# A change to a kernel

A Trainium2 kernel in raw Bass for eight cores. Each change is traced through the code before it is run; then its result is given, and at the end why.

## The inputs

From the reference program:

~~~python
kernel_name = 'mk_seq_postln_d1_jaxref_1024_ce3937'
def setup_inputs(seed: int = 0):
    np.random.seed(seed)
    _w = jnp.asarray
    def _L0_attn_setup():
        import jax, jax.numpy as jnp
        import numpy as np
        HEADS = 16
        NUM_CHUNKS = 8
        key = jax.random.key(seed)
        ks = jax.random.split(key, 6)
        B, T, C = (4, 4096, 1024)
        s = 1.0 / np.sqrt(C)
        x = jax.random.normal(ks[0], (B, T, C), jnp.float32)
        Wqkv = jax.random.normal(ks[1], (3 * C, C), jnp.float32) * s
        Wout = jax.random.normal(ks[2], (C, C), jnp.float32) * s
        bout = jnp.zeros((C,), jnp.float32)
        Wl1 = jax.random.normal(ks[3], (64, 1), jnp.float32)
        bl1 = jnp.zeros((64,), jnp.float32)
        Wl2 = jax.random.normal(ks[4], (HEADS, 64), jnp.float32) * 0.125
        bl2 = jnp.zeros((HEADS,), jnp.float32)
        return dict(x=x, Wqkv=Wqkv, Wout=Wout, bout=bout, Wl1=Wl1, bl1=bl1, Wl2=Wl2, bl2=bl2)
    _L0_attn_in = _L0_attn_setup()
    def _L0_ffn_setup():
        import jax, jax.numpy as jnp
        import numpy as np
        E = 8
        key = jax.random.key(seed)
        k0, k1, k2, k3 = jax.random.split(key, 4)
        B, S, H, F = (4, 4096, 1024, 4096)
        x = jax.random.normal(k0, (B, S, H), jnp.float32)
        Wr = jax.random.normal(k1, (E, H), jnp.float32) * 0.02
        W1 = jax.random.normal(k2, (E, H, F), jnp.float32) * 0.02
        b1 = jnp.zeros((E, F), jnp.float32)
        W2 = jax.random.normal(k3, (E, F, H), jnp.float32) * 0.02
        b2 = jnp.zeros((E, H), jnp.float32)
        return {'x': x, 'Wr': Wr, 'W1': W1, 'b1': b1, 'W2': W2, 'b2': b2}
    _L0_ffn_in = _L0_ffn_setup()
    _d = {
        "L0_attn_x": _L0_attn_in["x"],
        "L0_attn_Wqkv": _L0_attn_in["Wqkv"],
        "L0_attn_Wout": _L0_attn_in["Wout"],
        "L0_attn_bout": _L0_attn_in["bout"],
        "L0_attn_Wl1": _L0_attn_in["Wl1"],
        "L0_attn_bl1": _L0_attn_in["bl1"],
        "L0_attn_Wl2": _L0_attn_in["Wl2"],
        "L0_attn_bl2": _L0_attn_in["bl2"],
        "L0_ffn_Wr": _L0_ffn_in["Wr"],
        "L0_ffn_W1": _L0_ffn_in["W1"],
        "L0_ffn_b1": _L0_ffn_in["b1"],
        "L0_ffn_W2": _L0_ffn_in["W2"],
        "L0_ffn_b2": _L0_ffn_in["b2"],
    }
    _x0 = _d["L0_attn_x"]
    _d["L0_attn_x"] = jax.random.normal(jax.random.fold_in(jax.random.key(seed), 1), (8, 2048, 1024), dtype=_x0.dtype)
    del _x0
    return _d
~~~

## The kernel

This version passes the check below. Parts that the changes do not touch are left out, as marked.

~~~python
import numpy as np
import ml_dtypes
import concourse.bass as bass
import concourse.mybir as mybir
from concourse.bass_utils import run_bass_kernel_spmd
F32 = mybir.dt.float32
BF16 = mybir.dt.bfloat16
I32 = mybir.dt.int32
AF = mybir.ActivationFunctionType
ALU = mybir.AluOpType
AX = mybir.AxisListType
T = 2048
C = 1024
H = 16
FF = 4096
NE = 8
EPS = 1e-5
MAGIC = 0x5F1FFFF9
K1 = 0.703952253
K2 = 2.38924456
NP = 32
NU = 64
NT = 16
HS = 68
SEM_NAMES = (
    "cst", "lc", "c_id", "bout_in", "b2_in", "pos", "iota", "logpos", "h1", "small",
    "lam_mm", "lam", "lam0", "lsplit", "c_sel", "warm", "x0c", "l0_mm", "l0_out", "v1_mm", "v1_out", "ln_set",
    "tr_mm", "tr_out", "b6_mm", "b6_out", "b7_mm", "b7_out", "sc_mm", "av_mm", "av_out",
    "mx", "ex", "rc", "psc", "xb", "bn", "mv", "lnv", "rs", "nw", "nrm", "nrmb",
    "h_mm", "gelu", "y_mm", "z2", "rt_mm", "rt_sb", "rtt_mm", "rsm", "rex", "p7", "nmr",
    "x1t0", "x1t1", "x1id", "xb2", "bn2", "mv2", "lnv2", "rs2", "nrm2",
) + tuple(f"wq{j}" for j in range(8)) + tuple(f"wk{j}" for j in range(8)) \
  + tuple(f"wv{n}" for n in range(4)) + tuple(f"wo{n}" for n in range(4)) \
  + tuple(f"xt{b}{n}" for b in range(2) for n in range(4)) \
  + tuple(f"xs{n}" for n in range(2)) \
  + tuple(f"xr_in{i}" for i in range(6)) + tuple(f"z_st{i}" for i in range(6)) \
  + tuple(f"w1img{i}" for i in range(4)) + tuple(f"w2img{i}" for i in range(8)) \
  + tuple(f"w1_in{i}" for i in range(4)) + tuple(f"w2_in{i}" for i in range(8)) \
  + tuple(f"x1_in{i}" for i in range(2)) + tuple(f"out{i}" for i in range(4))
WO_HS = [21 + 2 * w for w in range(16)] + [53, 57, 59, 61, 63, 64, 65, 66]
WO_BY_HS = {i: w for w, i in enumerate(WO_HS)}
LN1_HS = [WO_HS[2 * t + 1] + 1 for t in range(12)]
LN1_BY_HS = {i: t for t, i in enumerate(LN1_HS)}
Z1_STEP = {(i + 1) // 2: t for t, i in enumerate(LN1_HS[:11])}
X1_DMA = 9
X1_STEP = {(i + 1) // 2 + 1: t for t, i in enumerate(LN1_HS[:X1_DMA])}
X1_BY_HS = {66: 9, 67: 10}
SLOT = [(t + 2) % 6 for t in range(NT)]
TURN = [SLOT[:t].count(SLOT[t]) for t in range(NT)]
def x_chunk_at(i):
    s, r = divmod(i - 2, 16)
    return (s + 1, r // 2) if 1 <= s <= 2 and r in (0, 2, 4, 6) else None
TR_USERS = []
B6_USERS = []
B7_USERS = []
for i in range(HS):
    g, odd = divmod(i, 2)
    if i >= 4:
        TR_USERS.append(("t", i - 4))
    if not odd:
        if g < NP:
            B6_USERS.append(("q", g))
            B7_USERS += [("l", g), ("k", g)] if g else [("k", g)]
    else:
        if g == 0:
            B6_USERS.append(("v", 0))
        if 0 < g < NP - 1:
            B6_USERS.append(("v", g + 1))
    if i in WO_BY_HS:
        B7_USERS.append(("wo", WO_BY_HS[i]))
    if i in X1_BY_HS:
        TR_USERS.append(("x1", X1_BY_HS[i]))
B7_USERS += [("wo", w) for w in range(24, 32)]
TR_USERS += [("x1", t) for t in range(11, 16)]
TR_AT = {b: n + 1 for n, b in enumerate(TR_USERS)}
B6_AT = {b: n + 1 for n, b in enumerate(B6_USERS)}
B7_AT = {b: n + 1 for n, b in enumerate(B7_USERS)}
def build_nc():
    nc = bass.Bass("TRN2", target_bir_lowering=False, dynamic_dma_scratch_size=16384)
    x_d = nc.dram_tensor("x", [T, C], F32, kind="ExternalInput")
    xt_d = nc.dram_tensor("xt", [4, 128, 4096], F32, kind="ExternalInput")
    wqk_d = nc.dram_tensor("wqk", [16, 128, 1024], F32, kind="ExternalInput")
    wv_d = nc.dram_tensor("wv", [4, 128, 2048], F32, kind="ExternalInput")
    wo_d = nc.dram_tensor("wo", [4, 128, 2048], F32, kind="ExternalInput")
    bout_d = nc.dram_tensor("bout", [C], F32, kind="ExternalInput")
    cst_d = nc.dram_tensor("cst", [128, 160], F32, kind="ExternalInput")
    lc_d = nc.dram_tensor("lc", [128, 88], F32, kind="ExternalInput")
    w1_d = nc.dram_tensor("w1", [C, FF], F32, kind="ExternalInput")
    w2_d = nc.dram_tensor("w2", [FF, C], F32, kind="ExternalInput")
    b2_d = nc.dram_tensor("b2", [C], F32, kind="ExternalInput")
    out_d = nc.dram_tensor("out", [T, C], F32, kind="ExternalOutput")
    w1img_d = nc.dram_tensor("w1img", [128, 32768], BF16, kind="Internal")
    w2img_d = nc.dram_tensor("w2img", [128, 32768], BF16, kind="Internal")
    z1_d = nc.dram_tensor("z1d", [T, C], F32, kind="Internal")
# ... lines 95 to 98 left out
    sel_d = nc.inline_tensor(sel_np.reshape(128, 1024), name="csel")
    ident_bf_d = nc.inline_tensor(np.eye(128, dtype=ml_dtypes.bfloat16), name="cidbf")
    A = nc.alloc_sbuf_tensor
# ... lines 102 to 121 left out
    wqkvT = A("wqkvT", [128, 24576], BF16)
# ... lines 123 to 140 left out
    sel = at("sel", [128, 1024], BF16, offset=a_w2 + 24576)
# ... lines 142 to 144 left out
    xring = at("xring", [128, 4096], F32, offset=a_w1f)
    h1 = at("h1", [64, 2048], F32, offset=a_x1T)
    lamrow = at("lamrow", [16, 2048], F32, offset=a_x1T + 8192)
    iota = at("iota_sb", [64, 512], F32, offset=a_x1T + 16384)
    lc = at("lc_sb", [128, 88], F32, offset=a_x1T + 18432)
    lmid = at("lmid", [16, 2048], BF16, offset=a_x1T + 24576)
    wl1col, bl1col, bl2col = lc[0:64, 16:17], lc[0:64, 17:18], lc[0:16, 18:19]
    identf = cst[:, 32:160]
    sc_ps = nc.alloc_psum_tensor("sc_ps", [128, 2048], F32)
    tr_ps = nc.alloc_psum_tensor("tr_ps", [128, 1024], BF16)
    av_ps = nc.alloc_psum_tensor("av_ps", [128, 512], F32)
    b6_ps = nc.alloc_psum_tensor("b6_ps", [128, 512], F32)
    b7_ps = nc.alloc_psum_tensor("b7_ps", [128, 512], F32)
    y_ps = (tr_ps[:, :].bitcast(F32), av_ps[:, :], b6_ps[:, :], b7_ps[:, :])
    sem = {s: nc.alloc_semaphore(name=s) for s in SEM_NAMES}
    def ap(t, row, np_, p0, c0, *dims):
        return bass.AP(t, p0 * row + c0, [[row, np_], *[list(d) for d in dims]])
    def xa(t, jh=None):
        buf, o = (xring, SLOT[t] * 1024) if SLOT[t] < 4 else (xres, (SLOT[t] - 4) * 1024)
        if jh is None:
            return buf[:, o:o + 1024]
        return buf[:, o + jh * 512:o + jh * 512 + 512]
    def xf(t, jh=None):
        o = (t % 2) * 1024
        if jh is None:
            return xres[:, o:o + 1024]
        return xres[:, o + jh * 512:o + jh * 512 + 512]
    def rows(d, t):
        return bass.AP(d, t * 128 * 1024, [[1024, 128], [1, 1024]])
    W1_PLACE = (2, 0, 1)
    def w1_at(f, cc):
        fb, f8 = divmod(f, 8)
        if fb == 3:
            return w1f[:, cc * 1024 + f8 * 128:cc * 1024 + f8 * 128 + 128]
        o = W1_PLACE[fb] * 8192 + cc * 1024 + f8 * 128
        return w1r[:, o:o + 128]
    W2_PLACE = (0, 1, 2, 4, 5, 6, 7, 3)
    def w2_at(f, jh):
        o = W2_PLACE[f // 4] * 4096 + (f % 4) * 1024 + jh * 512
        return w2sb[:, o:o + 512]
    def sync_program(e):
        e.dma_start(lc[:, :], lc_d.ap()).then_inc(sem["lc"], 16)
        xs_load(e, 0)
        e.dma_start(sel[:, :], sel_d.ap()).then_inc(sem["c_sel"], 16)
        e.dma_start(identbf[:, :], ident_bf_d.ap()).then_inc(sem["c_id"], 16)
        e.dma_start(cst[:, :], cst_d.ap()).then_inc(sem["cst"], 16)
        for step in range(36):
            if step == 31:
                e.wait_ge(sem["b6_mm"], B6_AT[("v", 31)])
                w1_load(e, 0)
            if step == 5:
                e.wait_ge(sem["x0c"], 2)
            if 5 <= step < 11:
                e.wait_ge(sem["b7_out"], B7_AT[("k", step)])
                if step == 7:
                    e.dma_start(bbc[:, :], bass.AP(bout_d, 0, [[0, 128], [1, 1024]])).then_inc(sem["bout_in"], 16)
                xa_load(e, step - 5)
            if step in Z1_STEP:
                z1_store(e, Z1_STEP[step])
            if step in X1_STEP:
                x1_dma(e, X1_STEP[step])
            if step - 3 in Z1_STEP and Z1_STEP[step - 3] + 6 < NT:
                xa_load(e, Z1_STEP[step - 3] + 6)
            if step == 31:
                e.wait_ge(sem["b7_mm"], B7_AT[("k", 31)])
                w1_load(e, 1)
                w1_load(e, 2)
        for t in range(11, 14):
            z1_store(e, t)
        e.wait_ge(sem["nrmb"], 2)
        for t in range(10, 14):
            e.wait_ge(sem[f"z_st{SLOT[t]}"], 16 * (TURN[t] + 1))
        e.wait_ge(sem["w1img3"], 128)
        e.dma_start(w1f[:, :], bass.AP(w1img_d, 3 * 8192, [[32768, 128], [1, 8192]])).then_inc(sem["w1_in3"], 16)
        z1_store(e, 14)
        e.wait_ge(sem["b7_mm"], B7_AT[("wo", 31)])
        for n in range(3, 7):
            w2_load(e, n)
        z1_store(e, 15)
        e.wait_ge(sem["xb"], 16)
        e.dma_start(bbc[:, :], bass.AP(b2_d, 0, [[0, 128], [1, 1024]])).then_inc(sem["b2_in"], 16)
        e.wait_ge(sem["tr_mm"], TR_AT[("x1", 15)])
        w2_load(e, 7)
        for t in range(2):
            e.wait_ge(sem["nrmb"], 3 + t)
            e.wait_ge(sem[f"z_st{SLOT[14 + t]}"], 16 * (TURN[14 + t] + 1))
            e.dma_start(xf(t), rows(z1_d, t)).then_inc(sem[f"x1_in{t}"], 16)
        for t in range(NT):
            for jh in range(2):
                e.wait_ge(sem["nrm2"], 2 * t + jh + 1)
                e.dma_start(bass.AP(out_d, t * 128 * 1024 + jh * 512, [[1024, 128], [1, 512]]),
                            xf(t, jh)).then_inc(sem[f"out{2 * (t % 2) + jh}"], 16)
            if t + 2 < NT:
                e.wait_ge(sem[f"out{2 * (t % 2)}"], 16 * (t // 2 + 1))
                e.wait_ge(sem[f"out{2 * (t % 2) + 1}"], 16 * (t // 2 + 1))
                e.dma_start(xf(t), rows(z1_d, t + 2)).then_inc(sem[f"x1_in{t % 2}"], 16)
        for n in range(4):
            e.wait_ge(sem[f"out{n}"], 128)
        e.nop()
    def xs_load(e, n):
        e.dma_start(xring[:, n * 1024:n * 1024 + 1024],
                    bass.AP(xt_d, n * 1024, [[4096, 128], [1, 1024]])).then_inc(sem[f"xs{n}"], 16)
    def x1_dma(e, t):
        s, tt = divmod(t, 4)
        e.wait_ge(sem["nrm"], t + 1)
        e.dma_start_transpose(ap(x1T, 16384, 128, 0, s * 4096 + tt * 128, (512, 8), (1, 128)),
                              x1bf[:, (t % 2) * 1024:(t % 2) * 1024 + 1024]).then_inc(sem[f"x1t{t % 2}"], 16)
    def w1_load(e, fb):
        e.wait_ge(sem[f"w1img{fb}"], 128)
        e.dma_start(w1r[:, W1_PLACE[fb] * 8192:W1_PLACE[fb] * 8192 + 8192],
                    bass.AP(w1img_d, fb * 8192, [[32768, 128], [1, 8192]])).then_inc(sem[f"w1_in{fb}"], 16)
    def z1_store(e, t):
        e.wait_ge(sem["b7_out"], B7_AT[("wo", 2 * t + 1)])
        e.dma_start(rows(z1_d, t), xa(t)).then_inc(sem[f"z_st{SLOT[t]}"], 16)
    def xa_load(e, t):
        if t >= 6:
            e.wait_ge(sem["nrm"], t - 5)
            e.wait_ge(sem[f"z_st{SLOT[t]}"], 16 * TURN[t])
        e.dma_start(xa(t), rows(x_d, t)).then_inc(sem[f"xr_in{SLOT[t]}"], 16)
    def w2_load(e, n):
        e.wait_ge(sem[f"w2img{n}"], 64)
        e.dma_start(w2sb[:, W2_PLACE[n] * 4096:W2_PLACE[n] * 4096 + 4096],
                    bass.AP(w2img_d, n * 4096, [[32768, 128], [1, 4096]])).then_inc(sem[f"w2_in{n}"], 16)
    def xt_load(e, s, n):
        o = (s % 2) * 4096 + n * 1024
        e.dma_start(xT[:, o:o + 1024], bass.AP(xt_d, s * 128 * 4096 + n * 1024, [[4096, 128], [1, 1024]])).then_inc(
            sem[f"xt{s % 2}{n}"], 16)
    def wq_load(e, j):
        e.dma_start(wqkvT[:, j * 1024:j * 1024 + 1024], bass.AP(wqk_d, j * 128 * 1024, [[1024, 128], [1, 1024]])).then_inc(
            sem[f"wq{j}"], 16)
    def wk_load(e, j):
        e.dma_start(wqkvT[:, (8 + j) * 1024:(8 + j) * 1024 + 1024],
                    bass.AP(wqk_d, (8 + j) * 128 * 1024, [[1024, 128], [1, 1024]])).then_inc(sem[f"wk{j}"], 16)
    def wv_load(e, n):
        e.dma_start(wqkvT[:, 16384 + n * 2048:16384 + n * 2048 + 2048],
                    bass.AP(wv_d, n * 128 * 2048, [[2048, 128], [1, 2048]])).then_inc(sem[f"wv{n}"], 16)
    def wo_load(e, n):
        e.dma_start(woT[:, n * 2048:n * 2048 + 2048],
                    bass.AP(wo_d, n * 128 * 2048, [[2048, 128], [1, 2048]])).then_inc(sem[f"wo{n}"], 16)
    def gpsimd_program(e):
        wq_load(e, 0)
        e.iota(iota[:, :], [[1, 512]], base=0, channel_multiplier=0,
               allow_small_or_imprecise_dtypes=True).then_inc(sem["iota"], 1)
        xt_load(e, 0, 2)
        wk_load(e, 0)
        xt_load(e, 0, 3)
        wv_load(e, 0)
        wq_load(e, 1)
        wk_load(e, 1)
        wv_load(e, 1)
        for j in range(2, 4):
            wq_load(e, j)
            wk_load(e, j)
        wv_load(e, 2)
        wv_load(e, 3)
        for j in range(4, 8):
            wq_load(e, j)
            wk_load(e, j)
        for n in range(4):
            xt_load(e, 1, n)
        for n in range(4):
            wo_load(e, n)
        for i in range(HS):
            g, odd = divmod(i, 2)
            u = i - 2
            if x_chunk_at(i) is not None:
                s, n = x_chunk_at(i)
                if n == 0:
                    e.wait_ge(sem["b6_mm"], B6_AT[("q", 8 * (s - 2) + 7)])
                    e.wait_ge(sem["b7_mm"], B7_AT[("k", 8 * (s - 2) + 7)])
                xt_load(e, s, n)
            if i in LN1_BY_HS:
                nmr_1(e, LN1_BY_HS[i])
            if 14 <= i < 66:
                image_dma(e, i - 14)
            if 0 <= u < NU:
                e.wait_ge(sem["rc"], u + 1)
                for j in range(4):
# ... lines 323 to 332 left out
        for f in range(12):
            e.dma_start(w2sb[:, f * 1024:f * 1024 + 1024],
                        bass.AP(w2_d, f * 128 * C, [[C, 128], [1, 1024]])).then_inc(sem[f"w2_in{f // 4}"], 16)
        for t in range(12, 16):
            nmr_1(e, t)
    def nmr_1(e, t):
        if t < 12:
            e.wait_ge(sem["rs"], t + 1)
        else:
            e.wait_ge(sem["nw"], 9 * (t - 11))
        e.tensor_scalar(nmr[:, t:t + 1], mv[:, 2 * t:2 * t + 1], rstd[:, t:t + 1], -1.0, ALU.mult, ALU.mult).then_inc(sem["nmr"], 1)
    def image_dma(e, n):
        if n < 32:
            fb, cc = divmod(n, 8)
            e.dma_start(bass.AP(w1img_d, fb * 8192 + cc * 1024, [[32768, 128], [1, 1024]]),
                        bass.AP(w1_d, cc * 128 * FF + fb * 1024, [[FF, 128], [1, 1024]])).then_inc(sem[f"w1img{fb}"], 16)
        else:
            f = n - 20
            e.dma_start(bass.AP(w2img_d, f * 1024, [[32768, 128], [1, 1024]]),
                        bass.AP(w2_d, f * 128 * C, [[C, 128], [1, 1024]])).then_inc(sem[f"w2img{f // 4}"], 16)
    def add_bout(e, t):
        if t == 0:
            e.wait_ge(sem["bout_in"], 16)
        e.wait_ge(sem[f"xr_in{SLOT[t]}"], 16 * (TURN[t] + 1))
        e.tensor_tensor(xa(t), xa(t), bbc[:, :], ALU.add).then_inc(sem["xb"], 1)
    def tensor_program(e):
        def mm(out, lhsT, rhs, start, stop):
            return e.matmul(out, lhsT, rhs, start=start, stop=stop, skip_group_check=True)
        def tr_bank(unit):
            if TR_AT[unit] > 1:
                e.wait_ge(sem["tr_out"], TR_AT[unit] - 1)
        def b6_bank(unit):
            if B6_AT[unit] > 1:
                e.wait_ge(sem["b6_out"], B6_AT[unit] - 1)
        def b7_bank(unit):
            if B7_AT[unit] > 1:
                e.wait_ge(sem["b7_out"], B7_AT[unit] - 1)
        def eight(dst, src):
            for cc in range(8):
                i = e.transpose(dst[:, cc * 128:cc * 128 + 128], src(cc), identbf[:, :])
            return i
        def x1_transpose(t):
            tr_bank(("x1", t))
            if t < 12:
                e.wait_ge(sem["nrm"], t + 1)
            else:
                e.wait_ge(sem["nrmb"], t - 11)
            o = (t % 2) * 1024
            eight(tr_ps, lambda cc: x1bf[:, o + cc * 128:o + cc * 128 + 128]).then_inc(sem["tr_mm"], 1)
        def xt_ready(s, n):
            e.wait_ge(sem[f"xt{s % 2}{n}"], 16 * (s // 2 + (1 if s % 2 or n >= 2 else 0)))
        def xT_at(s, cc, c0, n):
            o = (s % 2) * 4096 + cc * 512 + c0
            return xT[:, o:o + n]
        def q_unit(g):
            s, p = divmod(g, 8)
            b6_bank(("q", g))
            if s == 0:
                e.wait_ge(sem[f"wq{p}"], 16)
            for cc in range(8):
                if s and p == 0 and cc % 2 == 0:
                    xt_ready(s, cc // 2)
                i = mm(b6_ps[:, :], wqkvT[:, p * 1024 + cc * 128:p * 1024 + cc * 128 + 128], xT_at(s, cc, 0, 512), cc == 0, cc == 7)
            i.then_inc(sem["b6_mm"], 1)
        def zeros(n):
            for _ in range(n):
                mm(av_ps[:, :], pex[:, 512:640], pex[:, 0:512], True, True)
        def first_qk():
            def q(*ccs):
                for cc in ccs:
                    i = mm(b6_ps[:, :], wqkvT[:, cc * 128:cc * 128 + 128], xT_at(0, cc, 0, 512), cc == 0, cc == 7)
                return i
            def k(*ccs):
                for cc in ccs:
                    i = mm(b7_ps[:, :], wqkvT[:, 8192 + cc * 128:8192 + cc * 128 + 128], xT_at(0, cc, 0, 512), cc == 0, cc == 7)
                return i
            e.wait_ge(sem["warm"], 1)
            zeros(10)
            e.wait_ge(sem["lc"], 16)
            lam_unit(0)
            zeros(14)
            e.wait_ge(sem["wq0"], 16)
            e.wait_ge(sem["x0c"], 1)
            q(0, 1)
            lam_unit(1)
            lam_unit(2)
            e.wait_ge(sem["x0c"], 2)
            q(2, 3)
            xt_ready(0, 2)
            q(4, 5)
            lam_unit(3)
            e.wait_ge(sem["wk0"], 16)
            k(0, 1, 2, 3, 4, 5)
            xt_ready(0, 3)
            q(6, 7).then_inc(sem["b6_mm"], 1)
            k(6, 7).then_inc(sem["b7_mm"], 1)
            e.wait_ge(sem["c_sel"], 16)
            e.wait_ge(sem["lsplit"], 5)
            mm(av_ps[:, :], sel[:, 0:128], lamq[:, 0:512], True, True).then_inc(sem["l0_mm"], 1)
        def k_unit(g):
            s, p = divmod(g, 8)
            b7_bank(("k", g))
            if s == 0:
                e.wait_ge(sem[f"wk{p}"], 16)
            for cc in range(8):
                o = (8 + p) * 1024 + cc * 128
                i = mm(b7_ps[:, :], wqkvT[:, o:o + 128], xT_at(s, cc, 0, 512), cc == 0, cc == 7)
            i.then_inc(sem["b7_mm"], 1)
        def v_unit(m):
            s, r = divmod(m, 8)
            hv, tt = divmod(r, 4)
            if m != 1:
                b6_bank(("v", m))
            if m < 4:
                bank = y_ps[0] if m == 1 else b6_ps
                a, half = divmod(m, 2)
                e.wait_ge(sem[f"wv{a}"], 16)
                for t2 in range(2):
                    for cc in range(8):
                        o = 16384 + a * 2048 + cc * 256
                        i = mm(bank[:, t2 * 256:t2 * 256 + 256], xT_at(0, cc, (2 * half + t2) * 128, 128),
                               wqkvT[:, o:o + 256], cc == 0, cc == 7)
            else:
                for cc in range(8):
                    if s and r == 0 and cc % 2 == 0:
                        xt_ready(s, cc // 2)
                    if m == 4 and cc % 4 == 0:
                        e.wait_ge(sem[f"wv{2 + cc // 4}"], 16)
                    wv = ap(wqkvT, 24576, 128, 0, 16384 + cc * 256, (2048, 2), (1, 256)) if hv == 0 else \
                        wqkvT[:, 20480 + cc * 512:20480 + cc * 512 + 512]
                    i = mm(b6_ps[:, :], xT_at(s, cc, tt * 128, 128), wv, cc == 0, cc == 7)
            i.then_inc(sem["v1_mm" if m == 1 else "b6_mm"], 1)
        def wo_unit(w):
            s, r = divmod(w, 8)
            tt, jh = divmod(r, 2)
            b7_bank(("wo", w))
            if r == 0:
                e.wait_ge(sem["av_out"], 8 * s + 8)
            for cc in range(8):
                if w < 2 and cc % 4 == 0:
                    e.wait_ge(sem[f"wo{2 * jh + cc // 4}"], 16)
                o = (s % 2) * 4096 + cc * 512 + tt * 128
                i = mm(b7_ps[:, :], aoT[:, o:o + 128], woT[:, jh * 4096 + cc * 512:jh * 4096 + cc * 512 + 512], cc == 0, cc == 7)
            i.then_inc(sem["b7_mm"], 1)
        def score_pair(g):
            e.wait_ge(sem["b6_out"], B6_AT[("q", g)])
            e.wait_ge(sem["b7_out"], B7_AT[("k", g)])
            if g:
                e.wait_ge(sem["ex"], 2 * g)
            else:
                e.wait_ge(sem["lam"], 4)
            for c in range(2):
                o = (g % 4) * 512 + c * 256
                for qb in range(2):
                    for hh in range(2):
                        i = mm(sc_ps[:, c * 1024 + hh * 512 + qb * 256:c * 1024 + hh * 512 + qb * 256 + 256],
                               ap(qT, 2048, 64, 64 * hh, o + qb * 128, (1, 128)),
                               ap(kT, 2048, 64, 64 * hh, o, (1, 256)), True, True)
                i.then_inc(sem["sc_mm"], 1)
        def p_transpose(u):
            tr_bank(("t", u))
            e.wait_ge(sem["psc"], u + 1)
            if u == 0:
                e.wait_ge(sem["v1_out"], 1)
                e.wait_ge(sem["c_id"], 16)
            for hh in range(2):
                for kb in range(2):
                    for qb in range(2):
                        o = (u % 4) * 1024 + (hh * 2 + qb) * 256 + kb * 128
                        d = (hh * 2 + kb) * 256 + qb * 128
                        i = e.transpose(tr_ps[:, d:d + 128], pex[:, o:o + 128], identbf[:, :])
            i.then_inc(sem["tr_mm"], 1)
        def av_pair(g):
            n = g // 4
            e.wait_ge(sem["tr_out"], TR_AT[("t", 2 * g + 1)])
            if g:
                e.wait_ge(sem["av_out"], g)
            e.wait_ge(sem["b6_out"], B6_AT[("v", 4 * n + 3 if n else 3 * (g // 2))])
            for c in range(2):
                for kb in range(2):
# ... lines 513 to 518 left out
        def h_unit(gi, f):
# ... lines 520 to 532 left out
            for cc in range(8):
                o = gi * 4096 + cc * 512
                i = mm(sc_ps[:, (n % 4) * 512:(n % 4) * 512 + 512], w1_at(f, cc), x1T[:, o:o + 512], cc == 0, cc == 7)
            i.then_inc(sem["h_mm"], 1)
        def y_unit(gi, tt, jh):
            n = 8 * gi + 2 * tt + jh
            if n >= 4:
                e.wait_ge(sem["z2"], n - 3)
            elif n == 2:
                e.wait_ge(sem["rsm"], 2)
            for f in range(32):
                if n < 2 and f % 4 == 0:
                    e.wait_ge(sem[f"w2_in{f // 4}"], 64 if f < 12 else 16)
                if tt == 0 and jh == 0:
                    e.wait_ge(sem["gelu"], 32 * gi + f + 1)
                i = mm(y_ps[n % 4], hT[:, f * 512 + tt * 128:f * 512 + tt * 128 + 128], w2_at(f, jh), f == 0, f == 31)
                if n == 0 and f == 15:
                    router_back()
            i.then_inc(sem["y_mm"], 1)
        def router_scores():
            e.wait_ge(sem["tr_out"], TR_AT[("x1", 15)])
            e.wait_ge(sem["b7_out"], B7_AT[("wo", 31)])
            e.wait_ge(sem["small"], 1)
            for cc in range(8):
                for s in range(4):
                    i = mm(ap(b7_ps, 512, 8, 32 * s, 0, (1, 512)), wrT[:, cc * 8:cc * 8 + 8],
                           x1T[:, s * 4096 + cc * 512:s * 4096 + cc * 512 + 512], cc == 0, cc == 7)
            i.then_inc(sem["rt_mm"], 1)
        def router_back():
            e.wait_ge(sem["rt_sb"], 1)
            e.wait_ge(sem["cst"], 16)
            for tt in range(4):
                i = e.transpose(b6_ps[:, tt * 128:tt * 128 + 128], lsc[:, tt * 128:tt * 128 + 128], identf)
            i.then_inc(sem["rtt_mm"], 1)
        def lam_unit(s):
            e.wait_ge(sem["h1"], s + 1)
            i = mm(ap(sc_ps, 2048, 16, 0, s * 512, (1, 512)), lc[0:64, 0:16], h1[:, s * 512:s * 512 + 512], True, True)
            i.then_inc(sem["lam_mm"], 1)
        def lam_rows(g):
            s, p = divmod(g, 8)
            b7_bank(("l", g))
            if p == 0:
                e.wait_ge(sem["lsplit"], 5 * s + 5)
            mm(b7_ps[:, :], sel[:, p * 128:p * 128 + 128], lamq[:, s * 512:s * 512 + 512], True, True).then_inc(sem["b7_mm"], 1)
        first_qk()
        for i in range(HS):
            g, odd = divmod(i, 2)
            u = i - 2
            if i == 64:
                p_transpose(u - 2)
            if 0 <= u < NU and not odd:
                score_pair(u // 2)
            first = odd and i not in WO_BY_HS and i - 1 not in X1_BY_HS
            if first and 0 <= u - 2 < NU:
                p_transpose(u - 2)
            if not odd and 0 < g < NP:
                lam_rows(g)
            if not odd and 0 < g < NP:
                q_unit(g)
            if odd:
                if g == 0:
                    v_unit(0)
                if g + 1 < NP:
                    v_unit(g + 1)
            if i == 66:
                wo_unit(WO_BY_HS[i])
            if not first and 0 <= u - 2 < NU and i != 64:
                p_transpose(u - 2)
            if not odd and 0 < g < NP:
                k_unit(g)
            if i in WO_BY_HS and i != 66:
                wo_unit(WO_BY_HS[i])
            if i == 67:
                h_unit(0, 1)
            if 0 <= u - 2 < NU and (u - 2) % 2:
                av_pair((u - 2) // 2)
            if i in X1_BY_HS:
                x1_transpose(X1_BY_HS[i])
# ... lines 611 to 622 left out
                router_scores()
        for gi in range(4):
            if gi:
                for f in range(32):
                    h_unit(gi, f)
            for tt in range(4):
                for jh in range(2):
                    y_unit(gi, tt, jh)
    def scalar_program(e):
        xs_load(e, 1)
        e.wait_ge(sem["pos"], 1)
        e.activation(lnt[:, 2:3], posb[:, 4:5], AF.Ln).then_inc(sem["ln_set"], 1)
        e.wait_ge(sem["ln_set"], 1)
        e.wait_ge(sem["iota"], 1)
        e.activation(h1[:, 0:512], iota[:, :], AF.Ln, bias=posb[0:64, 0:1], scale=1.0).then_inc(sem["logpos"], 1)
        e.wait_ge(sem["lc"], 16)
        e.wait_ge(sem["logpos"], 1)
        e.activation(h1[:, 0:512], h1[:, 0:512], AF.Relu, bias=bl1col, scale=wl1col).then_inc(sem["h1"], 1)
        for s in range(1, 4):
            e.activation(h1[:, s * 512:s * 512 + 512], iota[:, :], AF.Ln, bias=posb[0:64, s:s + 1], scale=1.0).then_inc(sem["logpos"], 1)
        e.wait_ge(sem["logpos"], 4)
        for s in range(1, 4):
            e.activation(h1[:, s * 512:s * 512 + 512], h1[:, s * 512:s * 512 + 512], AF.Relu,
                         bias=bl1col, scale=wl1col).then_inc(sem["h1"], 1)
        for s in range(4):
            e.wait_ge(sem["lam_mm"], s + 1)
            e.activation(lamrow[:, s * 512:s * 512 + 512], ap(sc_ps, 2048, 16, 0, s * 512, (1, 512)), AF.Sigmoid,
                         bias=bl2col, scale=1.0).then_inc(sem["lam"], 1)
        q_out(e, 0)
        e.wait_ge(sem["l0_mm"], 1)
        e.copy(lams[:, 0:512], av_ps[:, :]).then_inc(sem["l0_out"], 1)
        e.activation(lnt[:, 2:3], posb[:, 4:5], AF.Exp).then_inc(sem["ln_set"], 1)
        e.wait_ge(sem["ln_set"], 2)
        for i in range(HS):
            g, odd = divmod(i, 2)
            u = i - 2
            if i in LN1_BY_HS and i != 65:
                rstd_rows(e, LN1_BY_HS[i])
            if not odd and 0 < g < NP:
                lam_out(e, g)
            if 0 <= u < NU:
                e.wait_ge(sem["mx"], u + 1)
                if u >= 4:
# ... lines 666 to 669 left out
                exp_part(e, u, 1)
            if odd and 0 <= u < NU:
                exp_part(e, u, 2)
                exp_part(e, u, 3).then_inc(sem["ex"], 1)
            if not odd and 0 < g < NP:
                q_out(e, g)
            if odd:
                if g == 0:
                    v_out(e, 0)
                if g + 1 < NP:
                    v_out(e, g + 1)
            if not odd and 0 <= u < NU:
                exp_part(e, u, 2)
                exp_part(e, u, 3).then_inc(sem["ex"], 1)
            if 0 <= u - 2 < NU and (u - 2) % 2:
                av_out(e, (u - 2) // 2)
            if i == 65:
# ... lines 687 to 706 left out
    def rstd_rows(e, t):
        e.wait_ge(sem["mv"], t + 1)
        e.activation(lnt[:, 2:3], mv[:, 2 * t + 1:2 * t + 2], AF.Ln, bias=posb[:, 4:5], scale=1.0).then_inc(sem["lnv"], 1)
        e.wait_ge(sem["lnv"], t + 1)
        e.activation(rstd[:, t:t + 1], lnt[:, 2:3], AF.Exp, scale=-0.5).then_inc(sem["rs"], 1)
    def ln1_act(e, t):
        e.wait_ge(sem["nmr"], t + 1)
        if 2 <= t < X1_DMA + 2:
            e.wait_ge(sem[f"x1t{t % 2}"], 16 * (t // 2))
        elif t >= 2:
            e.wait_ge(sem["tr_mm"], TR_AT[("x1", t - 2)])
        e.activation(x1bf[:, (t % 2) * 1024:(t % 2) * 1024 + 1024], xa(t), AF.Identity, bias=nmr[:, t:t + 1],
                     scale=rstd[:, t:t + 1]).then_inc(sem["nrm"], 1)
    def rstd_out(e, t):
        e.wait_ge(sem["mv2"], t + 1)
        e.activation(lnt[:, 2:3], mv2[:, (t % 2) * 2 + 1:(t % 2) * 2 + 2], AF.Ln, bias=posb[:, 4:5], scale=1.0).then_inc(sem["lnv2"], 1)
        e.wait_ge(sem["lnv2"], t - 11)
        e.activation(rs2[:, t % 2:t % 2 + 1], lnt[:, 2:3], AF.Exp, scale=-0.5).then_inc(sem["rs2"], 1)
    def gelu(e, n):
        gi, f = divmod(n, 32)
        e.wait_ge(sem["h_mm"], n + 1)
        if gi and f == 0:
            e.wait_ge(sem["y_mm"], 8 * gi)
        if n == 0:
            e.wait_ge(sem["sc_mm"], 64)
            e.wait_ge(sem["cst"], 16)
        if n == 24:
            e.wait_ge(sem["av_mm"], 32)
        e.activation(hT[:, f * 512:f * 512 + 512], sc_ps[:, (n % 4) * 512:(n % 4) * 512 + 512], AF.Gelu,
                     bias=cst[:, f:f + 1], scale=1.0).then_inc(sem["gelu"], 1)
    def exp_part(e, u, j):
        b = (u % 2) * 4 + j
        return e.activation(pex[:, (u % 4) * 1024 + j * 256:(u % 4) * 1024 + j * 256 + 256],
                            sc_ps[:, (u % 2) * 1024 + j * 256:(u % 2) * 1024 + j * 256 + 256], AF.Exp,
                            bias=nm[:, b:b + 1], scale=1.0, accum_out=sm[:, b:b + 1])
    def lam_out(e, g):
        e.wait_ge(sem["b7_mm"], B7_AT[("l", g)])
        if g >= 2:
            e.wait_ge(sem["b7_out"], B7_AT[("k", g - 2)])
        e.copy(lams[:, (g % 2) * 512:(g % 2) * 512 + 512], b7_ps[:, :]).then_inc(sem["b7_out"], 1)
    def q_out(e, g):
        e.wait_ge(sem["b6_mm"], B6_AT[("q", g)])
        if g >= 4:
            e.wait_ge(sem["sc_mm"], 2 * (g - 4) + 2)
        e.mul(qT[:, (g % 4) * 512:(g % 4) * 512 + 512], b6_ps[:, :], 0.125).then_inc(sem["b6_out"], 1)
    def v_out(e, m):
        n, tt = divmod(m, 4)
        if m == 1:
            e.wait_ge(sem["v1_mm"], 1)
        else:
            e.wait_ge(sem["b6_mm"], B6_AT[("v", m)])
        if n >= 2 and tt == 0:
            e.wait_ge(sem["av_mm"], 4 * (n - 2) + 4)
        if m < 4:
            a, half = divmod(m, 2)
            e.copy(ap(vtok, 4096, 128, 0, half * 1024 + a * 256, (512, 2), (1, 256)),
                   (y_ps[0] if m == 1 else b6_ps[:, :]).rearrange("p (a b) -> p a b", a=2)).then_inc(
                sem["v1_out" if m == 1 else "b6_out"], 1)
        else:
            o = (n % 2) * 2048 + tt * 512
            e.copy(vtok[:, o:o + 512], b6_ps[:, :]).then_inc(sem["b6_out"], 1)
    def av_out(e, g):
        s, p = divmod(g, 8)
        e.wait_ge(sem["av_mm"], g + 1)
        if s >= 2 and p == 0:
            e.wait_ge(sem["b7_mm"], B7_AT[("wo", 8 * (s - 2) + 7)])
        o = (s % 2) * 4096 + p * 512
        e.copy(aoT[:, o:o + 512], av_ps[:, :]).then_inc(sem["av_out"], 1)
    def x1_rows(e, t):
        e.wait_ge(sem[f"x1_in{t % 2}"], 16 * (t // 2 + 1))
        e.activation(xf(t), xf(t), AF.Identity, bias=nmr[:, t:t + 1], scale=rstd[:, t:t + 1]).then_inc(sem["x1id"], 1)
    def vector_program(e):
        e.memset(pex[:, 0:640], 0.0).then_inc(sem["warm"], 1)
# ... lines 780 to 787 left out
        lam_split(e, 0)
        e.wait_ge(sem["lc"], 16)
        e.tensor_copy(wrT[:, :], lc[:, 24:88]).then_inc(sem["small"], 1)
        e.memset(lsc[:, :], 0.0).then_inc(sem["lam0"], 1)
        for i in range(HS):
# ... lines 793 to 830 left out
    def pt_out(e, v):
        e.wait_ge(sem["tr_mm"], TR_AT[("t", v)])
        if v >= 2:
            e.wait_ge(sem["av_mm"], v // 2)
        e.tensor_copy(pts[:, (v % 2) * 1024:(v % 2) * 1024 + 1024], tr_ps[:, :]).then_inc(sem["tr_out"], 1)
    def row_max(e, u):
        e.wait_ge(sem["sc_mm"], u + 1)
        e.tensor_reduce(nm[:, (u % 2) * 4:(u % 2) * 4 + 4],
                        ap(sc_ps, 2048, 128, 0, (u % 2) * 1024, (256, 4), (1, 256)),
                        AX.X, ALU.max, negate=True).then_inc(sem["mx"], 1)
    def eight_of(t):
        return t[:, :].rearrange("p (a b) -> p a b", a=8)
# ... lines 843 to 855 left out
    def k_out(e, g):
        e.wait_ge(sem["b7_mm"], B7_AT[("k", g)])
        if g:
            e.wait_ge(sem["b7_out"], B7_AT[("l", g)])
        else:
            e.wait_ge(sem["l0_out"], 1)
        if g >= 4:
            e.wait_ge(sem["sc_mm"], 2 * (g - 4) + 2)
        e.tensor_tensor(kT[:, (g % 4) * 512:(g % 4) * 512 + 512], b7_ps[:, :], lams[:, (g % 2) * 512:(g % 2) * 512 + 512],
                        ALU.mult).then_inc(sem["b7_out"], 1)
    def z1_half(e, w):
        t, jh = divmod(w, 2)
        e.wait_ge(sem["b7_mm"], B7_AT[("wo", w)])
        e.wait_ge(sem["xb"], t + 1)
        e.tensor_tensor(xa(t, jh), b7_ps[:, :], xa(t, jh), ALU.add).then_inc(sem["b7_out"], 1)
    def z1_stats(e, w):
        t, jh = divmod(w, 2)
        e.wait_ge(sem["b7_out"], B7_AT[("wo", w)])
        if t:
            e.wait_ge(sem["mv"], t)
        e.bn_stats(bns[:, jh * 6:jh * 6 + 6], xa(t, jh)).then_inc(sem["bn"], 1)
        if jh:
            e.wait_ge(sem["bn"], w + 1)
            e.bn_aggr(mv[:, 2 * t:2 * t + 2], bns[:, 0:12]).then_inc(sem["mv"], 1)
# ... lines 880 to 893 left out
    def ln1_rows(e, t):
        e.wait_ge(sem["mv"], t + 1)
        rsqrt(e, 9 * (t - 12), mv[:, 2 * t + 1:2 * t + 2], rstd[:, t:t + 1])
        e.wait_ge(sem["nw"], 9 * (t - 12) + 9)
        e.wait_ge(sem["tr_mm"], TR_AT[("x1", t - 2)])
        e.tensor_scalar(x1bf[:, (t % 2) * 1024:(t % 2) * 1024 + 1024], xa(t), mv[:, 2 * t:2 * t + 1], rstd[:, t:t + 1],
                        ALU.subtract, ALU.mult).then_inc(sem["nrmb"], 1)
    def x1_out(e, t):
        s, tt = divmod(t, 4)
        e.wait_ge(sem["tr_mm"], TR_AT[("x1", t)])
        e.tensor_copy(ap(x1T, 16384, 128, 0, s * 4096 + tt * 128, (512, 8), (1, 128)), eight_of(tr_ps)).then_inc(sem["tr_out"], 1)
    def router_out(e):
        e.wait_ge(sem["rt_mm"], 1)
# ... lines 907 to 912 left out
        e.wait_ge(sem["rsm"], 1)
        e.tensor_tensor(ex, logits, ap(rst, 48, 128, 0, 0, (4, 4), (1, 4), (0, 8)), ALU.subtract).then_inc(sem["rsm"], 1)
        e.wait_ge(sem["rex"], 1)
        e.tensor_reduce(s, ex, AX.X, ALU.add).then_inc(sem["rsm"], 1)
        e.wait_ge(sem["rsm"], 3)
        e.reciprocal(r, s).then_inc(sem["rsm"], 1)
        e.wait_ge(sem["rsm"], 4)
        e.tensor_tensor(p7[:, :], r, ap(lsc, 512, 128, 0, 7, (8, 16)), ALU.mult).then_inc(sem["p7"], 1)
    def ln2_tile(e, t):
        gi, tt = divmod(t, 4)
# ... lines 923 to 929 left out
        for jh in range(2):
            e.wait_ge(sem["y_mm"], 2 * t + jh + 1)
            e.scalar_tensor_tensor(xf(t, jh), y_ps[(2 * t + jh) % 4], p, xf(t, jh), ALU.mult, ALU.add).then_inc(sem["z2"], 1)
            e.wait_ge(sem["z2"], 2 * t + jh + 1)
            if t:
# ... lines 935 to 941 left out
        if t < 12:
            rsqrt(e, 36 + 9 * t, m[:, 1:2], r)
            e.wait_ge(sem["nw"], 36 + 9 * t + 9)
        else:
            e.wait_ge(sem["rs2"], t - 11)
        for jh in range(2):
# ... lines 948 to 951 left out
        def _(eng):
            tensor_program(eng)
        @block.vector
        def _(eng):
            vector_program(eng)
        @block.scalar
        def _(eng):
            scalar_program(eng)
        @block.gpsimd
        def _(eng):
            gpsimd_program(eng)
        @block.sync
        def _(eng):
            sync_program(eng)
    return nc
_NC_CACHE = None
def kernel(L0_attn_x, L0_attn_Wqkv, L0_attn_Wout, L0_attn_bout, L0_attn_Wl1,
# ... lines 969 to 971 left out
    x = np.ascontiguousarray(np.asarray(L0_attn_x, dtype=np.float32))
    wqkv = np.asarray(L0_attn_Wqkv, np.float32)
    wout = np.asarray(L0_attn_Wout, np.float32)
    wr = np.asarray(L0_ffn_Wr, np.float32)
    bl2 = np.asarray(L0_attn_bl2, np.float32)
    wl2 = np.asarray(L0_attn_Wl2, np.float32)
    cst = np.concatenate([np.asarray(L0_ffn_b1, np.float32)[NE - 1].reshape(32, 128).T,
                          np.eye(128, dtype=np.float32)], axis=1)
    lc = np.zeros((128, 88), np.float32)
    lc[0:64, 0:16] = wl2.T
    lc[0:64, 16] = np.asarray(L0_attn_Wl1, np.float32)[:, 0]
    lc[0:64, 17] = np.asarray(L0_attn_bl1, np.float32)
    lc[0:16, 18] = bl2
    lc[:, 24:88] = wr.reshape(NE, 8, 128).transpose(2, 1, 0).reshape(128, 64)
    common = {
        "wqk": np.ascontiguousarray(wqkv[:2 * C].reshape(16, 128, 8, 128).transpose(0, 3, 2, 1).reshape(16, 128, 1024)),
        "wv": np.ascontiguousarray(np.concatenate([
            wqkv[2 * C:2 * C + 512].reshape(2, 256, 8, 128).transpose(0, 3, 2, 1).reshape(2, 128, 2048),
            wqkv[2 * C + 512:].reshape(512, 2, 4, 128).transpose(1, 3, 2, 0).reshape(2, 128, 2048)], axis=0)),
        "wo": np.ascontiguousarray(wout.reshape(2, 512, 2, 4, 128).transpose(0, 2, 4, 3, 1).reshape(4, 128, 2048)),
        "bout": np.ascontiguousarray(np.asarray(L0_attn_bout, np.float32)),
        "cst": np.ascontiguousarray(cst),
        "lc": lc,
        "w1": np.ascontiguousarray(np.asarray(L0_ffn_W1, np.float32)[NE - 1]),
        "w2": np.ascontiguousarray(np.asarray(L0_ffn_W2, np.float32)[NE - 1]),
        "b2": np.ascontiguousarray(np.asarray(L0_ffn_b2, np.float32)[NE - 1]),
    }
    in_maps = [dict(common, x=np.ascontiguousarray(x[b]),
                    xt=np.ascontiguousarray(x[b].reshape(4, 512, 8, 128).transpose(0, 3, 2, 1).reshape(4, 128, 4096)))
               for b in range(8)]
    res = run_bass_kernel_spmd(nc, in_maps, core_ids=list(range(8)))
    out = np.stack([np.asarray(res.results[b]["out"], dtype=np.float32)
                    for b in range(8)], axis=0)
    return out
~~~

## The check

Each version is built for the chip and then run in the instruction-level simulator with its race detector on. The run must end, and the outputs must be finite and agree with the reference within bounds. A version can fail by a data race, a semaphore race, a deadlock, NaN or inf, wrong values, a read of memory that it has not written, or a refusal by the build. The simulator fills memory that was never written with NaN and refuses most reads of bytes that still belong to an earlier tile. The race detector takes semaphore waits and drains, with what follows from them, as order. Queue order serves between TensorE's matmuls and transposes, except in the row-tile case below; on another engine it does not order a compute instruction's write after an earlier compute instruction's read, whatever the distance. It also counts as data races, when nothing orders them, two engines on one PSUM bank and 32-partition quadrant, reads included; two matmuls from different row tiles of one tiling mode into one bank and quadrant; and two Pool instructions in which different Q7 cores both read or both write the same 16 partitions, the cores being counted from each operand's start partition. A wait on an engine's compute instruction covers its earlier compute instructions. Most reads of SBUF or PSUM bytes last written under another tensor's name are refused, padding included.

## Change 1, to the kernel above

~~~diff
--- before.py
+++ after.py
@@ -30,7 +30,7 @@
     "h_mm", "gelu", "y_mm", "z2", "rt_mm", "rt_sb", "rtt_mm", "rsm", "rex", "p7", "nmr",
     "x1t0", "x1t1", "x1id", "xb2", "bn2", "mv2", "lnv2", "rs2", "nrm2",
 ) + tuple(f"wq{j}" for j in range(8)) + tuple(f"wk{j}" for j in range(8)) \
-  + tuple(f"wv{n}" for n in range(4)) + tuple(f"wo{n}" for n in range(4)) \
+  + ("wv0b", "c_sel2") + tuple(f"wv{n}" for n in range(4)) + tuple(f"wo{n}" for n in range(4)) \
   + tuple(f"xt{b}{n}" for b in range(2) for n in range(4)) \
   + tuple(f"xs{n}" for n in range(2)) \
   + tuple(f"xr_in{i}" for i in range(6)) + tuple(f"z_st{i}" for i in range(6)) \
@@ -185,7 +185,9 @@
     def sync_program(e):
         e.dma_start(lc[:, :], lc_d.ap()).then_inc(sem["lc"], 16)
         xs_load(e, 0)
-        e.dma_start(sel[:, :], sel_d.ap()).then_inc(sem["c_sel"], 16)
+        e.dma_start(sel[:, 0:128], bass.AP(sel_d, 0, [[1024, 128], [1, 128]])).then_inc(sem["c_sel"], 16)
+        e.wait_ge(sem["wv0"], 16)
+        e.dma_start(sel[:, 128:1024], bass.AP(sel_d, 128, [[1024, 128], [1, 896]])).then_inc(sem["c_sel2"], 16)
         e.dma_start(identbf[:, :], ident_bf_d.ap()).then_inc(sem["c_id"], 16)
         e.dma_start(cst[:, :], cst_d.ap()).then_inc(sem["cst"], 16)
         for step in range(36):
@@ -278,6 +280,9 @@
     def wv_load(e, n):
         e.dma_start(wqkvT[:, 16384 + n * 2048:16384 + n * 2048 + 2048],
                     bass.AP(wv_d, n * 128 * 2048, [[2048, 128], [1, 2048]])).then_inc(sem[f"wv{n}"], 16)
+    def wv0_load(e, wh):
+        e.dma_start(wqkvT[:, 16384 + wh * 1024:16384 + wh * 1024 + 1024],
+                    bass.AP(wv_d, wh * 1024, [[2048, 128], [1, 1024]])).then_inc(sem["wv0b" if wh else "wv0"], 16)
     def wo_load(e, n):
         e.dma_start(woT[:, n * 2048:n * 2048 + 2048],
                     bass.AP(wo_d, n * 128 * 2048, [[2048, 128], [1, 2048]])).then_inc(sem[f"wo{n}"], 16)
@@ -288,7 +293,8 @@
         xt_load(e, 0, 2)
         wk_load(e, 0)
         xt_load(e, 0, 3)
-        wv_load(e, 0)
+        wv0_load(e, 0)
+        wv0_load(e, 1)
         wq_load(e, 1)
         wk_load(e, 1)
         wv_load(e, 1)
@@ -407,17 +413,17 @@
                     i = mm(b7_ps[:, :], wqkvT[:, 8192 + cc * 128:8192 + cc * 128 + 128], xT_at(0, cc, 0, 512), cc == 0, cc == 7)
                 return i
             e.wait_ge(sem["warm"], 1)
-            zeros(10)
+            zeros(26)
             e.wait_ge(sem["lc"], 16)
             lam_unit(0)
-            zeros(14)
+            zeros(5)
             e.wait_ge(sem["wq0"], 16)
             e.wait_ge(sem["x0c"], 1)
             q(0, 1)
             lam_unit(1)
-            lam_unit(2)
             e.wait_ge(sem["x0c"], 2)
             q(2, 3)
+            lam_unit(2)
             xt_ready(0, 2)
             q(4, 5)
             lam_unit(3)
@@ -441,27 +447,37 @@
         def v_unit(m):
             s, r = divmod(m, 8)
             hv, tt = divmod(r, 4)
-            if m != 1:
-                b6_bank(("v", m))
+            b6_bank(("v", m))
             if m < 4:
-                bank = y_ps[0] if m == 1 else b6_ps
-                a, half = divmod(m, 2)
-                e.wait_ge(sem[f"wv{a}"], 16)
+                half = m % 2
+                e.wait_ge(sem["wv1"], 16)
                 for t2 in range(2):
                     for cc in range(8):
-                        o = 16384 + a * 2048 + cc * 256
-                        i = mm(bank[:, t2 * 256:t2 * 256 + 256], xT_at(0, cc, (2 * half + t2) * 128, 128),
-                               wqkvT[:, o:o + 256], cc == 0, cc == 7)
+                        i = mm(b6_ps[:, t2 * 256:t2 * 256 + 256], xT_at(0, cc, (2 * half + t2) * 128, 128),
+                               ap(wqkvT, 24576, 128, 0, 18432 + cc * 128, (1024, 2), (1, 128)), cc == 0, cc == 7)
             else:
                 for cc in range(8):
                     if s and r == 0 and cc % 2 == 0:
                         xt_ready(s, cc // 2)
                     if m == 4 and cc % 4 == 0:
                         e.wait_ge(sem[f"wv{2 + cc // 4}"], 16)
-                    wv = ap(wqkvT, 24576, 128, 0, 16384 + cc * 256, (2048, 2), (1, 256)) if hv == 0 else \
+                    wv = ap(wqkvT, 24576, 128, 0, 16384 + cc * 128, (1024, 4), (1, 128)) if hv == 0 else \
                         wqkvT[:, 20480 + cc * 512:20480 + cc * 512 + 512]
                     i = mm(b6_ps[:, :], xT_at(s, cc, tt * 128, 128), wv, cc == 0, cc == 7)
-            i.then_inc(sem["v1_mm" if m == 1 else "b6_mm"], 1)
+            i.then_inc(sem["b6_mm"], 1)
+        def first_v(wh):
+            e.wait_ge(sem["wv0b" if wh else "wv0"], 16)
+            if wh == 0:
+                b6_bank(("v", 0))
+            for half in range(2):
+                bank = y_ps[0] if half else b6_ps
+                for t2 in range(2):
+                    for cc in range(8):
+                        o = 16384 + wh * 1024 + cc * 128
+                        i = mm(bank[:, t2 * 256 + wh * 128:t2 * 256 + wh * 128 + 128], xT_at(0, cc, (2 * half + t2) * 128, 128),
+                               wqkvT[:, o:o + 128], cc == 0, cc == 7)
+                if wh:
+                    i.then_inc(sem["v1_mm" if half else "b6_mm"], 1)
         def wo_unit(w):
             s, r = divmod(w, 8)
             tt, jh = divmod(r, 2)
@@ -573,6 +589,8 @@
             b7_bank(("l", g))
             if p == 0:
                 e.wait_ge(sem["lsplit"], 5 * s + 5)
+            if g == 1:
+                e.wait_ge(sem["c_sel2"], 16)
             mm(b7_ps[:, :], sel[:, p * 128:p * 128 + 128], lamq[:, s * 512:s * 512 + 512], True, True).then_inc(sem["b7_mm"], 1)
         first_qk()
         for i in range(HS):
@@ -580,7 +598,7 @@
             u = i - 2
             if i == 64:
                 p_transpose(u - 2)
-            if 0 <= u < NU and not odd:
+            if 2 <= u < NU and not odd:
                 score_pair(u // 2)
             first = odd and i not in WO_BY_HS and i - 1 not in X1_BY_HS
             if first and 0 <= u - 2 < NU:
@@ -591,8 +609,10 @@
                 q_unit(g)
             if odd:
                 if g == 0:
-                    v_unit(0)
-                if g + 1 < NP:
+                    first_v(0)
+                    score_pair(0)
+                    first_v(1)
+                elif g + 1 < NP:
                     v_unit(g + 1)
             if i == 66:
                 wo_unit(WO_BY_HS[i])
@@ -635,13 +655,11 @@
         e.wait_ge(sem["ln_set"], 1)
         e.wait_ge(sem["iota"], 1)
         e.activation(h1[:, 0:512], iota[:, :], AF.Ln, bias=posb[0:64, 0:1], scale=1.0).then_inc(sem["logpos"], 1)
-        e.wait_ge(sem["lc"], 16)
-        e.wait_ge(sem["logpos"], 1)
-        e.activation(h1[:, 0:512], h1[:, 0:512], AF.Relu, bias=bl1col, scale=wl1col).then_inc(sem["h1"], 1)
         for s in range(1, 4):
             e.activation(h1[:, s * 512:s * 512 + 512], iota[:, :], AF.Ln, bias=posb[0:64, s:s + 1], scale=1.0).then_inc(sem["logpos"], 1)
+        e.wait_ge(sem["lc"], 16)
         e.wait_ge(sem["logpos"], 4)
-        for s in range(1, 4):
+        for s in range(4):
             e.activation(h1[:, s * 512:s * 512 + 512], h1[:, s * 512:s * 512 + 512], AF.Relu,
                          bias=bl1col, scale=wl1col).then_inc(sem["h1"], 1)
         for s in range(4):
@@ -986,7 +1004,7 @@
     common = {
         "wqk": np.ascontiguousarray(wqkv[:2 * C].reshape(16, 128, 8, 128).transpose(0, 3, 2, 1).reshape(16, 128, 1024)),
         "wv": np.ascontiguousarray(np.concatenate([
-            wqkv[2 * C:2 * C + 512].reshape(2, 256, 8, 128).transpose(0, 3, 2, 1).reshape(2, 128, 2048),
+            wqkv[2 * C:2 * C + 512].reshape(2, 2, 128, 8, 128).transpose(0, 4, 1, 3, 2).reshape(2, 128, 2048),
             wqkv[2 * C + 512:].reshape(512, 2, 4, 128).transpose(1, 3, 2, 0).reshape(2, 128, 2048)], axis=0)),
         "wo": np.ascontiguousarray(wout.reshape(2, 512, 2, 4, 128).transpose(0, 2, 4, 3, 1).reshape(4, 128, 2048)),
         "bout": np.ascontiguousarray(np.asarray(L0_attn_bout, np.float32)),
~~~

### Trace

1. The diff, in its order.
   - `SEM_NAMES`: adds `wv0b`, `c_sel2`.
   - sync: `sel` is loaded as columns 0:128 (`c_sel`), then, after a wait on `wv0`, columns 128:1024 (`c_sel2`).
   - `wv0_load`: a half of `wv` block 0, 1024 columns at 16384 or 17408 of `wqkvT`; gpsimd issues both halves.
   - `first_qk`: `zeros` counts 26 and 5; `lam_unit(2)` moves after `q(2, 3)`.
   - `v_unit`: new weight addressing; the m == 1 branch goes. `first_v(wh)` is new on `b6_ps` and `y_ps[0]`.
   - `lam_rows`: wait on `c_sel2` at g == 1.
   - Main loop: `score_pair(0)` moves from i = 2 to between the halves of `first_v`.
   - scalar: all four Ln now come before all four Relu.
   - Host: `wv` rows 0..511 are laid out anew.

2. Semaphore count. The literal tuple holds 10+12+9+12+11+10 = 64 names, and the generated ones 8+8+4+4+8+2+6+6+4+8+4+8+2+4 = 76. With two more that is 142. The Trainium skill's overview gives 256 on the core, of which some are reserved; space likely remains.

3. Does the host layout match the addresses? `reshape(2, 2, 128, 8, 128)` names (a, wh, col, cc, p); `transpose(0, 4, 1, 3, 2)` gives (a, p, wh, cc, col). Within a row the offset is wh*1024 + cc*128 + col, for V column a*256 + wh*128 + col. `wv0_load` with wh = 1 copies source columns 1024..2047 with row pitch 2048 to 17408..18431, which matches.
   - `first_v`: `16384 + wh * 1024 + cc * 128`, 128 columns: a = 0, right.
   - m = 2, 3: `18432 + cc * 128, (1024, 2), (1, 128)`: a = 1, both wh, 256 columns in order.
   - m = 8 (s = 1, hv = 0): `(1024, 4), (1, 128)` from 16384 + cc*128 steps (a, wh) as 0, 1024, 2048, 3072. The last element, cc = 7, is 16384+896+3072+127 = 20479, below the hv = 1 weights at 20480.
   - m = 4: hv = 1, untouched 20480 range.

   Addresses agree for the first, middle and last forms.

4. Does the output of `first_v` match what `v_out` reads? `v_out(0)` reads `b6_ps` as two blocks of 256; block t2 must hold tokens t2*128.. and V columns 0..255. `first_v` writes t2*256 + wh*128, so wh = 0 fills 0:128 and 256:384, and wh = 1 fills 128:256 and 384:512. Half 1 goes to `y_ps[0]`, read by `v_out(1)` with tokens 256..511. All 512 columns of both banks are filled.

5. Does a later start flag spoil an earlier group? Each group of eight matmuls runs to cc == 7 before the next begins in that bank. The Trainium skill's PSUM page says `first_mm` clears bits, not data, over the bank. A finished group's columns are never accumulated into again, and later groups use disjoint columns. In `v_unit(2)` the two t2 groups also run one after the other. No partial sum is open when a start arrives.

6. Counters of bank 6. `B6_USERS` begins q0 (1), v0 (2), q1 (3), v2 (4). `first_v(0)` calls `b6_bank(("v", 0))`, waiting `b6_out` >= 1, which `q_out(e, 0)` gives before the scalar loop. Only `first_v(1)` increments: half 0 puts `b6_mm` at 2, half 1 puts `v1_mm` at 1. `v_out` waits exactly for those, so scalar cannot read a half-filled bank. The loop calls `v_unit(g + 1)` only for g >= 1, so m = 1 never reaches the unconditional `b6_bank`, for which there would be no key. `tr_ps` has no earlier user, and `p_transpose(0)` still waits `v1_out` >= 1 before writing it.

7. Can `score_pair(0)` before `first_v(1)` close a cycle? It waits `b6_out` >= 1 (scalar, before its loop), `b7_out` >= 1 from `k_out(0)`, and `lam` >= 4. `k_out(0)` needs `b7_mm` >= 1 from `first_qk` and `l0_out`, a scalar copy also before the loop, after `l0_mm`, which PE issued already. Scalar's first wait on V is `v_out(0)` at i = 1, past all these. The vector loop's order is left out; no printed vector line waits for `v1_out` or for v0. The wait graph closes forward.
   - The two scalar producers finish without anything from `first_v`.
   - At i = 2 `2 <= u` fails, and at i = 4 `score_pair(1)` waits `ex` >= 2, so each pair runs once.

8. PSUM conflicts from the early scores. `lam_unit` used all four banks of `sc_ps`; scalar's reads are done at `lam` >= 4. Row maxima read banks 0 and 1 only after `sc_mm` >= 1. During `first_v(1)` half 1 PE writes the `tr_ps` bank while scalar reads the `b6_ps` bank: different banks.

9. The two-part `sel`. `first_qk` reads 0:128 after `c_sel`. `lam_rows(1)` is the first read at 128 or above and waits `c_sel2` >= 16; PE's later reads follow it on the same queue. `bass.AP(sel_d, 128, [[1024, 128], [1, 896]])` ends at column 1023. `sel` is later overlaid by `w2sb`; printed `w2_load` waits `b7_mm` for wo 31, past a PE instruction that waited on both parts.

10. Does sync's wait on `wv0` hang? Pool's commands up to `wv0_load(e, 0)` have no waits, so it arrives. `identbf` and `cst` come later but are waited on by `c_id` and `cst` in printed readers.

11. Who waits for each weight half? `first_v` waits `wv0` and `wv0b`; `v_unit(2)` waits `wv1`. The m = 8 read of all four blocks follows on PE. The `w1_load(e, 0)` overwrite at 16384 waits `b6_mm` for v31, after these. Each semaphore has one DMA, so 16 means landed.

12. Scalar reorder. Four Ln raise `logpos` to 4 and the wait for 4 precedes every in-place Relu, so the same-engine read-after-write is covered. The `lc` wait still precedes `bl1col`, `wl1col`. `h1` counts s = 0..3 in order, as `lam_unit(s)` expects. `posb` is read after `pos` >= 1; its writer lines are left out, and Ln for s = 1..3 carried no further vector wait earlier either, so its coverage did not change.

13. `first_qk`: `zeros` writes only `av_ps` from memset `pex`; the later `l0` matmul starts afresh on TensorE. `lam_unit(2)` in a different bank does not disturb the open `b6_ps` group, and `lam_mm` keeps its order.

14. Weighing. No fault emerged. The riskiest access is the split filling of `b6_ps` and `tr_ps` around `score_pair(0)`; it is closed by `if wh:` before the single `then_inc`, with `v_out` waiting `b6_mm` >= 2 and `v1_mm` >= 1. The forecast is a pass, with the unprinted vector loop order as the remaining doubt.

Verdict before the run: it passes the check (chance of passing: 88 in 100).

### Result

The version passed the check. It also gave the right result on a Trainium2 chip.

## Why change 1 passed

A near version failed with a semaphore race:

~~~text
SemaphoreRace: PE (I-128) waits for semaphore $114 c_sel >= 16, which can be met by SP (I-8471) (incremented it to 16) and also by SP (I-8473) (incremented it to 32): on hardware the wait may pass after either.
~~~

From that version to this one:

~~~diff
--- before.py
+++ after.py
@@ -31,5 +31,5 @@
     "x1t0", "x1t1", "x1id", "xb2", "bn2", "mv2", "lnv2", "rs2", "nrm2",
 ) + tuple(f"wq{j}" for j in range(8)) + tuple(f"wk{j}" for j in range(8)) \
-  + ("wv0b",) + tuple(f"wv{n}" for n in range(4)) + tuple(f"wo{n}" for n in range(4)) \
+  + ("wv0b", "c_sel2") + tuple(f"wv{n}" for n in range(4)) + tuple(f"wo{n}" for n in range(4)) \
   + tuple(f"xt{b}{n}" for b in range(2) for n in range(4)) \
   + tuple(f"xs{n}" for n in range(2)) \
@@ -188,5 +188,5 @@
         e.dma_start(sel[:, 0:128], bass.AP(sel_d, 0, [[1024, 128], [1, 128]])).then_inc(sem["c_sel"], 16)
         e.wait_ge(sem["wv0"], 16)
-        e.dma_start(sel[:, 128:1024], bass.AP(sel_d, 128, [[1024, 128], [1, 896]])).then_inc(sem["c_sel"], 16)
+        e.dma_start(sel[:, 128:1024], bass.AP(sel_d, 128, [[1024, 128], [1, 896]])).then_inc(sem["c_sel2"], 16)
         e.dma_start(identbf[:, :], ident_bf_d.ap()).then_inc(sem["c_id"], 16)
         e.dma_start(cst[:, :], cst_d.ap()).then_inc(sem["cst"], 16)
@@ -591,5 +591,5 @@
                 e.wait_ge(sem["lsplit"], 5 * s + 5)
             if g == 1:
-                e.wait_ge(sem["c_sel"], 32)
+                e.wait_ge(sem["c_sel2"], 16)
             mm(b7_ps[:, :], sel[:, p * 128:p * 128 + 128], lamq[:, s * 512:s * 512 + 512], True, True).then_inc(sem["b7_mm"], 1)
         first_qk()
~~~

The place that could most easily have broken is the split load of `sel`. Two DMAs now fill the table, and TensorE reads the first part early: `e.wait_ge(sem["c_sel"], 16)` in `first_qk`, before the matmul on `sel[:, 0:128]`.

In the near version both DMAs incremented `c_sel`, and `lam_rows(1)` waited for 32. SP held the second DMA only behind `e.wait_ge(sem["wv0"], 16)`, which says nothing about the first DMA's landing or about TensorE having passed its wait. The message states the consequence: the wait for 16 can be met by SP I-8471 or by I-8473. That is the rule that decides, and the Trainium skill's DMA page supports it: engines post their increments separately, so two DMAs in flight on one semaphore can make up a count of 16 before the first has fully landed.

Here the second DMA ends in `.then_inc(sem["c_sel2"], 16)`, and `lam_rows` has `if g == 1: e.wait_ge(sem["c_sel2"], 16)`. Each semaphore gets one DMA, so 16 means that DMA's data landed. Columns 128:1024 are first read by `lam_rows(1)`, after that wait. The halves of `wv` block 0 are kept apart likewise, by `wv0` and `wv0b`.

The trace in hindsight. The forecast was right. Step 9 gives the deciding order, each part of `sel` waited on by its own semaphore before its first read. Step 11 states the reason, "Each semaphore has one DMA, so 16 means landed", though for the weights; it was not applied to `c_sel` as a semaphore-race question. Step 14 placed the riskiest access at the split filling of `b6_ps` and `tr_ps`, not at this load.

Recounted against the code, step 2 has one false number: the last row of the literal tuple, from `x1t0` to `nrm2`, holds 9 names, not 10. The literal names are therefore 63, and with the 76 generated ones and the two new ones the total is 141, not 142. The conclusion that space remains stands.

Steps 7 and 12 leaned on left-out vector lines, the loop order and the writer of `posb`; the pass settles those doubts for the simulator, and the version also gave the right result on a chip.

To carry over. When one load is split into two DMAs and a reader waits for the first part alone, check that each part has its own semaphore, or that the second DMA cannot start before the first has landed or the first wait has passed.
